# Restaging of the last expert layer's software pipeline: transpose copy-out, SiLU, and the order of TensorE stages

A Trainium2 kernel in raw Bass, reviewed for correctness before it was run.

## The reference

~~~python
import numpy as np
import jax
import jax.numpy as jnp
def _softmax(x, axis=-1):
    return jax.nn.softmax(x, axis=axis)
def _gelu(x):
    return jax.nn.gelu(x, approximate=True)
def _silu(x):
    return jax.nn.silu(x)
def _sigmoid(x):
    return jax.nn.sigmoid(x)
def _layernorm(x, axis=-1, eps=1e-05):
    m = jnp.mean(x, axis=axis, keepdims=True)
    v = jnp.var(x, axis=axis, keepdims=True)
    return (x - m) / jnp.sqrt(v + eps)
def _scatter_add(tgt, idx, src, axis=0):
    return tgt.at[idx].add(src)
def _segment_sum(src, seg, n):
    return jax.ops.segment_sum(src, seg, n)
kernel_name = 'mk_adj_ffn_d2_adj_r2_dc3b48'
def setup_inputs(seed: int=0):
    np.random.seed(seed)
    _w = jnp.asarray
    def _rec_inputs():
        import jax
        import jax.numpy as jnp
        _gk = jax.random.key(seed)
        x = 7.22e-05 + 1 * jax.random.normal(jax.random.fold_in(_gk, 1), (32, 256, 128), jnp.float32)
        _a = jax.random.bernoulli(jax.random.fold_in(_gk, 2), 0.015625, (32, 256, 256))
        _a = jnp.logical_or(_a, jnp.swapaxes(_a, -1, -2))
        _a = jnp.logical_or(_a, jnp.eye(256, dtype=bool))
        _af = _a.astype(jnp.float32)
        _af = _af * jax.random.uniform(jax.random.fold_in(_gk, 3), (32, 256, 256), jnp.float32, 0.05, 1)
        adj = _af
        return (x, adj)
    x, adj = _rec_inputs()
    def _L0_gnn_setup():
        import jax, jax.numpy as jnp
        import numpy as np
        B, K, H = (32, 512, 128)
        LN_EPS = 1e-05
        def layer_norm(x, gamma, beta):
            mu = jnp.mean(x, axis=-1, keepdims=True)
            var = jnp.mean(jnp.square(x - mu), axis=-1, keepdims=True)
            return (x - mu) * jax.lax.rsqrt(var + LN_EPS) * gamma + beta
        key = jax.random.key(seed)
        k1, k2, k3, k4 = jax.random.split(key, 4)
        x = jax.random.normal(k1, (B, K, H), dtype=jnp.float32)
        adj = jax.random.uniform(k2, (B, K, K), dtype=jnp.float32)
        s = 1.0 / np.sqrt(H)
        W_rel = jax.random.normal(k3, (H, H), dtype=jnp.float32) * s
        b_rel = jnp.zeros((H,), dtype=jnp.float32)
        W_root = jax.random.normal(k4, (H, H), dtype=jnp.float32) * s
        ln_gamma = jnp.ones((H,), dtype=jnp.float32)
        ln_beta = jnp.zeros((H,), dtype=jnp.float32)
        return {'x': x, 'adj': adj, 'W_rel': W_rel, 'b_rel': b_rel, 'W_root': W_root, 'ln_gamma': ln_gamma, 'ln_beta': ln_beta}
    _L0_gnn_all = _L0_gnn_setup()
    _L0_gnn_in = {k: v for k, v in _L0_gnn_all.items() if k in ('W_rel', 'b_rel', 'W_root', 'ln_gamma', 'ln_beta')}
    del _L0_gnn_all
    def _L0_ffn_setup():
        import math
        import jax, jax.numpy as jnp
        import numpy as np
        CAPACITY_FACTOR = 1.25
        TOP_K = 2
        LN_EPS = 1e-05
        def _layer_norm(x, gamma, beta):
            mu = jnp.mean(x, axis=-1, keepdims=True)
            var = jnp.var(x, axis=-1, keepdims=True)
            return (x - mu) * jax.lax.rsqrt(var + LN_EPS) * gamma + beta
        key = jax.random.key(seed)
        ks = jax.random.split(key, 4)
        B, S, D, F, E = (8, 2048, 128, 256, 8)
        x = jax.random.normal(ks[0], (B, S, D), dtype=jnp.float32)
        Wr = jax.random.normal(ks[1], (D, E), dtype=jnp.float32) / np.sqrt(D)
        br = jnp.zeros((E,), jnp.float32)
        W1 = jax.random.normal(ks[2], (E, D, F), dtype=jnp.float32) / np.sqrt(D)
        b1 = jnp.zeros((E, F), jnp.float32)
        W2 = jax.random.normal(ks[3], (E, F, D), dtype=jnp.float32) / np.sqrt(F)
        b2 = jnp.zeros((E, D), jnp.float32)
        gamma = jnp.ones((D,), jnp.float32)
        beta = jnp.zeros((D,), jnp.float32)
        return {'x': x, 'Wr': Wr, 'br': br, 'W1': W1, 'b1': b1, 'W2': W2, 'b2': b2, 'gamma': gamma, 'beta': beta}
    _L0_ffn_all = _L0_ffn_setup()
    _L0_ffn_in = {k: v for k, v in _L0_ffn_all.items() if k in ('Wr', 'br', 'W1', 'b1', 'W2', 'b2', 'gamma', 'beta')}
    del _L0_ffn_all
    def _L1_gnn_setup():
        import jax, jax.numpy as jnp
        import numpy as np
        B, N, D = (4, 2048, 128)
        DENSITY = 0.02
        key = jax.random.key(seed)
        kx, ka1, ka2, kwt, kbt, kwh, kth = jax.random.split(key, 7)
        x = jax.random.normal(kx, (B, N, D), dtype=jnp.float32)
        mask = jax.random.uniform(ka1, (B, N, N)) < DENSITY
        vals = jax.random.uniform(ka2, (B, N, N), dtype=jnp.float32)
        adj = jnp.where(mask, vals, 0.0).astype(jnp.float32)
        s = 0.02
        W_t = s * jax.random.normal(kwt, (D, D), dtype=jnp.float32)
        b_t = s * jax.random.normal(kbt, (D,), dtype=jnp.float32)
        W_h = s * jax.random.normal(kwh, (D, D), dtype=jnp.float32)
        theta = s * jax.random.normal(kth, (D, D), dtype=jnp.float32)
        return {'x': x, 'adj': adj, 'W_t': W_t, 'b_t': b_t, 'W_h': W_h, 'theta': theta}
    _L1_gnn_all = _L1_gnn_setup()
    _L1_gnn_in = {k: v for k, v in _L1_gnn_all.items() if k in ('W_t', 'b_t', 'W_h', 'theta')}
    del _L1_gnn_all
    def _L1_ffn_setup():
        import jax, jax.numpy as jnp
        import numpy as np
        N_EXPERTS = 8
        TOP_K = 2
        key = jax.random.key(seed)
        ks = jax.random.split(key, 5)
        B, T, C, E, H = (8, 1024, 128, 8, 341)
        scale = 1.0 / np.sqrt(C)
        return {'x': jax.random.normal(ks[0], (B, T, C), dtype=jnp.float32), 'router_w': jax.random.normal(ks[1], (E, C), dtype=jnp.float32) * scale, 'w1': jax.random.normal(ks[2], (E, H, C), dtype=jnp.float32) * scale, 'w2': jax.random.normal(ks[3], (E, C, H), dtype=jnp.float32) * (1.0 / np.sqrt(H)), 'w3': jax.random.normal(ks[4], (E, H, C), dtype=jnp.float32) * scale}
    _L1_ffn_all = _L1_ffn_setup()
    _L1_ffn_in = {k: v for k, v in _L1_ffn_all.items() if k in ('router_w', 'w1', 'w2', 'w3')}
    del _L1_ffn_all
    return {'x': x, 'adj': adj, 'L0_gnn_W_rel': _L0_gnn_in['W_rel'], 'L0_gnn_b_rel': _L0_gnn_in['b_rel'], 'L0_gnn_W_root': _L0_gnn_in['W_root'], 'L0_gnn_ln_gamma': _L0_gnn_in['ln_gamma'], 'L0_gnn_ln_beta': _L0_gnn_in['ln_beta'], 'L0_ffn_Wr': _L0_ffn_in['Wr'], 'L0_ffn_br': _L0_ffn_in['br'], 'L0_ffn_W1': _L0_ffn_in['W1'], 'L0_ffn_b1': _L0_ffn_in['b1'], 'L0_ffn_W2': _L0_ffn_in['W2'], 'L0_ffn_b2': _L0_ffn_in['b2'], 'L0_ffn_gamma': _L0_ffn_in['gamma'], 'L0_ffn_beta': _L0_ffn_in['beta'], 'L1_gnn_W_t': _L1_gnn_in['W_t'], 'L1_gnn_b_t': _L1_gnn_in['b_t'], 'L1_gnn_W_h': _L1_gnn_in['W_h'], 'L1_gnn_theta': _L1_gnn_in['theta'], 'L1_ffn_router_w': _L1_ffn_in['router_w'], 'L1_ffn_w1': _L1_ffn_in['w1'], 'L1_ffn_w2': _L1_ffn_in['w2'], 'L1_ffn_w3': _L1_ffn_in['w3']}
def reference(x, adj, L0_gnn_W_rel, L0_gnn_b_rel, L0_gnn_W_root, L0_gnn_ln_gamma, L0_gnn_ln_beta, L0_ffn_Wr, L0_ffn_br, L0_ffn_W1, L0_ffn_b1, L0_ffn_W2, L0_ffn_b2, L0_ffn_gamma, L0_ffn_beta, L1_gnn_W_t, L1_gnn_b_t, L1_gnn_W_h, L1_gnn_theta, L1_ffn_router_w, L1_ffn_w1, L1_ffn_w2, L1_ffn_w3):
    import jax
    import jax.numpy as jnp
    def _L0_gnn_ref(x, adj, W_rel, b_rel, W_root, ln_gamma, ln_beta):
        import jax, jax.numpy as jnp
        import numpy as np
        B, K, H = (32, 512, 128)
        LN_EPS = 1e-05
        def layer_norm(x, gamma, beta):
            mu = jnp.mean(x, axis=-1, keepdims=True)
            var = jnp.mean(jnp.square(x - mu), axis=-1, keepdims=True)
            return (x - mu) * jax.lax.rsqrt(var + LN_EPS) * gamma + beta
        h = layer_norm(x, ln_gamma, ln_beta)
        agg = jnp.einsum('bij,bjh->bih', adj, h)
        conv = jnp.einsum('bkh,ho->bko', agg, W_rel) + b_rel + jnp.einsum('bkh,ho->bko', h, W_root)
        return x + jax.nn.relu(conv)
    def _L0_ffn_ref(x, Wr, br, W1, b1, W2, b2, gamma, beta):
        import math
        import jax, jax.numpy as jnp
        import numpy as np
        CAPACITY_FACTOR = 1.25
        TOP_K = 2
        LN_EPS = 1e-05
        def _layer_norm(x, gamma, beta):
            mu = jnp.mean(x, axis=-1, keepdims=True)
            var = jnp.var(x, axis=-1, keepdims=True)
            return (x - mu) * jax.lax.rsqrt(var + LN_EPS) * gamma + beta
        B, S, D = x.shape
        E = Wr.shape[1]
        N = B * S
        K = TOP_K
        logits = jnp.mean(x, axis=1) @ Wr + br
        routing_weights = jax.nn.softmax(logits, axis=-1)
        capacity = float(math.ceil(N * CAPACITY_FACTOR / E))
        expected_loads = routing_weights.sum(axis=0) * (N / B)
        scale = jnp.where(expected_loads > capacity, capacity / expected_loads, 1.0)
        routing_weights = jax.nn.softmax(routing_weights * scale, axis=-1)
        rw_tok = jnp.broadcast_to(routing_weights[:, None, :], (B, S, E)).reshape(N, E)
        top_w, top_i = jax.lax.top_k(rw_tok, K)
        top_w = jax.nn.softmax(top_w, axis=-1)
        xf = x.reshape(N, D)
        h = jax.nn.gelu(jnp.einsum('nd,edf->enf', xf, W1) + b1[:, None, :], approximate=False)
        y = jnp.einsum('enf,efd->end', h, W2) + b2[:, None, :]
        w_dense = jnp.zeros((N, E), x.dtype).at[jnp.arange(N)[:, None], top_i].add(top_w)
        out = jnp.einsum('ne,end->nd', w_dense, y).reshape(B, S, D)
        out = _layer_norm(out + x, gamma, beta)
        return out
    def _L1_gnn_ref(x, adj, W_t, b_t, W_h, theta):
        import jax, jax.numpy as jnp
        import numpy as np
        B, N, D = (4, 2048, 128)
        DENSITY = 0.02
        in_degrees = jnp.sum(adj, axis=-1)
        norm = jnp.power(in_degrees + 1e-06, -0.5)[..., None]
        f_hom = jnp.einsum('bnd,de->bne', x, theta) * norm
        f_hom = jnp.einsum('bnm,bmd->bnd', adj, f_hom) * norm
        f_het = jnp.einsum('bnd,de->bne', x, W_h)
        gate = jax.nn.sigmoid(jnp.einsum('bnd,de->bne', x, W_t) + b_t)
        out = gate * f_hom + (1.0 - gate) * f_het
        return jax.nn.elu(out)
    def _L1_ffn_ref(x, router_w, w1, w2, w3):
        import jax, jax.numpy as jnp
        import numpy as np
        N_EXPERTS = 8
        TOP_K = 2
        B, T, C = x.shape
        flat = x.reshape(-1, C)
        logits = flat @ router_w.T
        probs = jax.nn.softmax(logits, axis=-1)
        topk_probs, topk_idx = jax.lax.top_k(probs, TOP_K)
        topk_probs = topk_probs / (jnp.sum(topk_probs, axis=-1, keepdims=True) + 1e-09)
        onehot = jax.nn.one_hot(topk_idx, N_EXPERTS, dtype=flat.dtype)
        gates = jnp.einsum('nk,nke->ne', topk_probs, onehot)
        h1 = jnp.einsum('nc,ehc->neh', flat, w1)
        h3 = jnp.einsum('nc,ehc->neh', flat, w3)
        h = jax.nn.silu(h1) * h3
        y = jnp.einsum('neh,ech->nec', h, w2)
        out = jnp.einsum('ne,nec->nc', gates, y)
        return out.reshape(B, T, C)
    x = x + _L0_gnn_ref(_layernorm(x, axis=-1), adj, L0_gnn_W_rel, L0_gnn_b_rel, L0_gnn_W_root, L0_gnn_ln_gamma, L0_gnn_ln_beta)
    x = x + _L0_ffn_ref(_layernorm(x, axis=-1), L0_ffn_Wr, L0_ffn_br, L0_ffn_W1, L0_ffn_b1, L0_ffn_W2, L0_ffn_b2, L0_ffn_gamma, L0_ffn_beta)
    x = x + _L1_gnn_ref(_layernorm(x, axis=-1), adj, L1_gnn_W_t, L1_gnn_b_t, L1_gnn_W_h, L1_gnn_theta)
    x = x + _L1_ffn_ref(_layernorm(x, axis=-1), L1_ffn_router_w, L1_ffn_w1, L1_ffn_w2, L1_ffn_w3)
    return x
_drawn_inputs = setup_inputs
def setup_inputs(seed=0):
    import zlib
    import numpy as np
    out = dict(_drawn_inputs(seed))
    spreads = {'L0_gnn_b_rel': (0.0, 0.1),
     'L0_gnn_ln_gamma': (1.0, 0.2),
     'L0_gnn_ln_beta': (0.0, 0.1),
     'L0_ffn_br': (0.0, 0.1),
     'L0_ffn_b1': (0.0, 0.468),
     'L0_ffn_b2': (0.0, 0.365),
     'L0_ffn_gamma': (1.0, 0.2),
     'L0_ffn_beta': (0.0, 0.1)}
    factors = {'L1_gnn_W_t': 8.0, 'L1_gnn_b_t': 64.0, 'L1_gnn_theta': 3.286}
    for name, (base, spread) in spreads.items():
        noise = np.random.default_rng([zlib.crc32(name.encode()), seed]).standard_normal(out[name].shape)
        drawn = base * np.exp(spread * noise) if base else spread * noise
        out[name] = jnp.asarray(drawn.astype(out[name].dtype))
    for name, factor in factors.items():
        out[name] = (out[name] * factor).astype(out[name].dtype)
    return out
~~~

## The kernel before

This version passed the check below.

Parts that the change does not touch are left out, as marked.

~~~python
import concourse.bass as bass
from concourse import mybir
from contextlib import ExitStack
P = 128
UNROLL = 4
PEEL = 12
LN_EPS = 1e-5
DEG_EPS = 1e-6
def pipeline(eng, count, lag, step, peel=PEEL):
    whole = count // UNROLL
    for n in range(peel):
        step(n, n % UNROLL)
    with eng.Fori(peel // UNROLL, whole) as g:
        for u in range(UNROLL):
            step(g * UNROLL + u, u)
    for n in range(whole * UNROLL, count + lag):
        step(n, n % UNROLL)
def live(n, lag, count):
    return not isinstance(n, int) or 0 <= n - lag < count
def reused(eng, done, m, depth, per=1):
    if not isinstance(m, int) or m >= depth:
        eng.wait_ge(done, (m - depth + 1) * per)
def build(nc, x, adj, W_rel, b_rel, W_root, g_gamma, g_beta, Wr, br, W1, b1, W2, b2, f_gamma, f_beta,
          W_t, b_t, W_h, theta, router_w, w1, w2, w3, out):
    F32 = mybir.dt.float32
    ACT = mybir.ActivationFunctionType
    ALU = mybir.AluOpType
    AX = mybir.AxisListType
    B, S, D = x.shape
    T = S // P
    NT = B * T
    E, _, F = W1.shape
    FC = F // P
    K = 2
    H = w1.shape[1]
    HC = -(-H // P)
    HL = H - (HC - 1) * P
    NG = NT * K + E
    ROW = D + 4
    NOWHERE = 1.0e6
    CAPACITY = float(-(-B * S * 5 // (4 * E)))
    ctx = ExitStack()
    with ctx:
        def sb(name, shape, dt=F32):
            return ctx.enter_context(nc.sbuf_tensor(name, shape, dt))
        def pb(name, shape):
            return ctx.enter_context(nc.psum_tensor(name, shape, F32))
        def sem(name):
            return ctx.enter_context(nc.semaphore(name))
        def dram(name, shape, dt=F32):
            return nc.dram_tensor(name, shape, dt, kind="Internal").ap()
        adjT_dram = dram("adjT_dram", (B, P, T * S))
        X = sb("X", [P, NT, D])
# ... lines 54 to 57 left out
        rstd1 = sb("rstd1", [P, NT])
        ident = sb("ident", [P, P])
        hold = sb("hold", [1, 1])
        half = sb("half", [P, NT])
        NROW = 2 + 16 + 8
# ... lines 63 to 86 left out
        norm = sb("norm", [P, NT])
        w1T = sb("w1T", [D, E, H])
        w3T = sb("w3T", [D, E, H])
        w2T = sb("w2T", [P, E, HC, D])
        bias3 = sb("bias3", [P, NT])
        rstd3 = sb("rstd3", [P, NT])
        tri = sb("tri", [P, P])
        etab = sb("etab", [P, NG])
        etab_i = sb("etab_i", [1, NG], mybir.dt.int32)
        gidx = sb("gidx", [P, NG])
        tok_id = sb("tok_id", [P, NT])
        pad_row = sb("pad_row", [P, ROW])
        slots_dram = dram("slots_dram", (NG * P, ROW))
        y_dram = dram("y_dram", (K * NT * P, D))
        dispatch_i = sb("dispatch_i", [P, 4, K], mybir.dt.int32)
        scatter_i = sb("scatter_i", [P, 4], mybir.dt.int32)
        isk1 = sb("isk1", [P, 4, 1])
        gate = sb("gate", [P, NG])
        dest = sb("dest", [P, NG])
        padd = sb("padd", [P, 2])
        W1b = sb("W1b", [P, 4, K, F])
# ... lines 108 to 112 left out
        AJ = sb("AJ", [P, 4, T, S])
        AT = sb("AT", [P, 4, T, S])
# ... lines 115 to 131 left out
        PS = pb("PS", [P, 8, 512])
# ... lines 133 to 148 left out
        SR = NT * E
        R = [b2flat[:, SR * (i + 1):SR * (i + 2)].rearrange("p (t e) -> p t e", e=E) for i in range(7)]
# ... lines 151 to 162 left out
        XR = carve(4, ROW)
        XS = carve(4, ROW)
        xsT = carve(2, P)
        sg = carve(2, H)
        hh = carve(2, HC * P)
        hhT = carve(2, HC, P)
        YS = carve(4, D)
        pay = carve(NT, 4)
        slot_f = carve(NT, K)
        slot_i = carve(NT, K).bitcast(mybir.dt.int32)
        v_ = [carve(NT) for _ in range(8)]
        etmp = carve(NG, E)
        cnt = [carve(E) for _ in range(6)]
        cnt_i = carve(E).bitcast(mybir.dt.int32)
# ... lines 177 to 187 left out
        ab_a = sem("ab_a"); nb1 = sem("nb1"); f_nb = sem("f_nb"); c_nb = sem("c_nb"); c_nb3 = sem("c_nb3"); z_rdy = sem("z_rdy"); xx_rdy = sem("xx_rdy")
        z_ps = sem("z_ps"); hT_rdy = sem("hT_rdy"); hr_ps = sem("hr_ps"); hr_rdy = sem("hr_rdy")
        cv_ps = sem("cv_ps"); cv_bias = sem("cv_bias"); cv_read = sem("cv_read"); x1_rdy = sem("x1_rdy"); stat1 = sem("stat1"); q1_rdy = sem("q1_rdy"); pow1 = sem("pow1")
        xp_rdy = sem("xp_rdy"); xp_ps = sem("xp_ps"); xp_sb = sem("xp_sb")
        s_cst = sem("s_cst"); rlink = sem("rlink"); r_g = sem("r_g"); r_lg = sem("r_lg"); r_sub = sem("r_sub"); r_exp = sem("r_exp")
        r_wd8 = sem("r_wd8"); r_b2 = sem("r_b2"); r_b2w = sem("r_b2w"); r_b2d = sem("r_b2d"); r_b2b = sem("r_b2b"); r_done = sem("r_done"); r_eidx = sem("r_eidx")
        w_in = [sem(f"w_in{i}") for i in range(4)]
        f_h = sem("f_h"); f_g = sem("f_g"); f_y = sem("f_y"); f_xn = sem("f_xn"); f_xb = sem("f_xb"); f_xbeta = sem("f_xbeta")
        f_sum = sem("f_sum"); f_st = sem("f_st"); f_q = sem("f_q"); f_pow = sem("f_pow"); f_n = sem("f_n"); f_gm = sem("f_gm"); x2_rdy = sem("x2_rdy")
        s_wc = sem("s_wc"); c_deg = sem("c_deg"); c_norm = sem("c_norm")
        ws_in = [sem(f"ws_in{i}") for i in range(4)]
        wp_ps = sem("wp_ps"); wp_sb = sem("wp_sb")
        at_in = [sem(f"at_in{i}") for i in range(4)]
        c_st = sem("c_st"); c_q = sem("c_q"); c_pow = sem("c_pow"); c_z = sem("c_z"); c_zt = sem("c_zt"); c_xT = sem("c_xT"); c_p = sem("c_p")
        c_f1 = sem("c_f1"); c_pr = sem("c_pr"); c_hom = sem("c_hom"); c_o = sem("c_o"); c_mn = sem("c_mn"); c_exp = sem("c_exp")
        c_t2 = sem("c_t2"); x3_rdy = sem("x3_rdy"); c_st3 = sem("c_st3"); c_q3 = sem("c_q3"); c_pow3 = sem("c_pow3"); c_z3 = sem("c_z3"); c_z3t = sem("c_z3t"); c_x3T = sem("c_x3T")
        c_lgp = sem("c_lgp"); c_lg = sem("c_lg")
        qlink = sem("qlink"); q_sub = sem("q_sub"); q_exp = sem("q_exp"); q_M = sem("q_M"); q_rank = sem("q_rank"); q_read = sem("q_read"); q_done = sem("q_done")
        pad_out = sem("pad_out"); p_held = sem("p_held"); d_pad = sem("d_pad")
        d_row = sem("d_row"); d_sc = [sem(f"d_sc{i}") for i in range(4)]
        e_in = [sem(f"e_in{i}") for i in range(4)]
        e_xt = sem("e_xt"); e_xT = sem("e_xT"); e_is = sem("e_is"); e_gate = sem("e_gate"); e_dest = sem("e_dest"); e_h = sem("e_h"); e_silu = sem("e_silu"); e_hh = sem("e_hh")
        e_ht = sem("e_ht"); e_hT = sem("e_hT"); e_y = sem("e_y"); e_ys = sem("e_ys"); e_sc = [sem(f"e_sc{i}") for i in range(4)]
        o_in = [sem(f"o_in{i}") for i in range(4)]; o_b = sem("o_b"); o_out = [sem(f"o_out{i}") for i in range(4)]
        block = ctx.enter_context(nc.Block())
        L_Z, L_ZT, L_AT, L_HREL, L_CONV, L_X1, L_XP, L_XPT = 1, 2, 3, 3, 4, 5, 6, 7
        LAG1 = L_XPT
        L_Y, L_SUM, L_N, L_X2 = 1, 2, 3, 4
        LAG3 = L_X2
        M_Z, M_ZT, M_P, M_PR, M_HOM, M_O, M_X3, M_Z3, M_Z3T, M_LG, M_LGC = 1, 2, 3, 4, 5, 6, 7, 8, 9, 10, 11
        LAG4 = M_LGC
        N_XT, N_H, N_MUL, N_HT, N_Y, N_SC = 1, 2, 3, 4, 5, 6
        @block.sync
        def _(sp):
            sp.dma_start(rows[0:1, :], g_gamma.rearrange("(a c) -> a c", a=1)).then_inc(s_row, 16)
            sp.dma_start(rows[1:2, :], g_beta.rearrange("(a c) -> a c", a=1)).then_inc(s_row, 16)
            sp.dma_start(rows[2:18, :], b1.rearrange("e (f c) -> (e f) c", c=D)).then_inc(s_row, 16)
            sp.dma_start(rows[18:26, :], router_w).then_inc(s_row, 16)
            def load(n, u):
                if live(n, 0, B):
                    reused(sp, q_rdy, n, 4, per=3)
                    sp.dma_start(tokens(X, n), x[bass.ds(n, 1)].rearrange("o (t p) c -> p (o t) c", p=P)).then_inc(x_in[u], 16)
                    reused(sp, at_ps, n, 4)
                    sp.dma_start(AJ[:, u], adj[bass.ds(n, 1)].rearrange("o (t p) j -> p (o t) j", p=P)).then_inc(adj_in[u], 16)
                    if isinstance(n, int) and n == 1:
                        sp.dma_start(Wr_sb[:], Wr).then_inc(s_cst, 16)
                        for i, w in enumerate((theta, W_h, W_t)):
                            sp.dma_start(Wc[:, i], w).then_inc(s_wc, 16)
                        sp.dma_start(bt_row[:], b_t.rearrange("(a c) -> a c", a=1)).then_inc(s_wc, 16)
                        sp.dma_start(br_b[:], br.rearrange("(a c) -> a c", a=1).to_broadcast([P, E])).then_inc(s_cst, 16)
                        sp.dma_start(b2_sb[:], b2).then_inc(s_cst, 16)
                        sp.dma_start(fgam[:], f_gamma.rearrange("(a c) -> a c", a=1).to_broadcast([P, D])).then_inc(s_cst, 16)
                        sp.dma_start(fbet[:], f_beta.rearrange("(a c) -> a c", a=1).to_broadcast([P, D])).then_inc(s_cst, 16)
                    if isinstance(n, int) and n == 0:
                        sp.dma_start(Wg[:, 0], W_rel).then_inc(s_wg, 16)
                        sp.dma_start(Wg[:, 1], W_root).then_inc(s_wg, 16)
                        sp.dma_start(brel[:], b_rel.rearrange("(a c) -> a c", a=1).to_broadcast([P, D])).then_inc(s_wg, 16)
            pipeline(sp, B, 0, load)
            sp.wait_ge(r_b2w, 1)
            sp.dma_start(b2w_dram, b2w[:]).then_inc(r_b2d, 16)
            sp.wait_ge(r_b2d, 16)
            sp.dma_start(b2b[:].rearrange("p b c -> p (b c)"), b2w_dram.rearrange("b c -> (b c)").unsqueeze(0).to_broadcast([P, B * D])).then_inc(r_b2b, 16)
            sp.wait_ge(r_eidx, 1)
            def load_experts(n, u):
                if live(n, 0, B):
                    reused(sp, f_y, n, 4)
                    for k in range(K):
                        e = sp.value_load(eidx[0:1, bass.ds(n, 1), k:k + 1].rearrange("p b k -> p (b k)"), min_val=0, max_val=E - 1)
                        sp.dma_start(W1b[:, u, k], W1[bass.ds(e, 1)].rearrange("o d f -> d (o f)")).then_inc(w_in[u], 16)
                        sp.dma_start(W2b[:, u, k], W2[bass.ds(e, 1)].rearrange("o (c p) d -> p (o c) d", p=P)).then_inc(w_in[u], 16)
# ... lines 258 to 264 left out
            def load_raw(n, u):
# ... lines 266 to 269 left out
                for i, w in enumerate((w1, w3)):
                    dst = w_stage[:, u % 2, i * HC * P:(i + 1) * HC * P].rearrange("p (c d) -> p c d", c=HC)
                    sp.dma_start(dst[:, 0:HC - 1], w[one, 0:(HC - 1) * P].rearrange("o (c p) d -> p (o c) d", p=P)).then_inc(ws_in[u], 16)
                    sp.dma_start(dst[0:HL, HC - 1], w[one, (HC - 1) * P:H].rearrange("o p d -> (o p) d")).then_inc(ws_in[u], 16)
                sp.dma_start(w2_stage[:, u % 2, 0:H], w2[one].rearrange("o d h -> (o d) h")).then_inc(ws_in[u], 16)
            pipeline(sp, E, 0, load_raw, peel=4)
            for u in range(4):
                sp.wait_ge(d_sc[u], 16 * K * (NT // 4))
            def load_slots(n, u):
                reused(sp, e_gate, n, 4, per=2)
                reused(sp, e_xt, n, 4)
                sp.dma_start(XS[:, u], slots_dram[bass.ds(n * P, P)]).then_inc(e_in[u], 16)
            pipeline(sp, NG, 0, load_slots, peel=4)
            for u in range(4):
                sp.wait_ge(e_sc[u], 16 * (NG // 4))
            def load_y(n, u):
                if live(n, 0, NT // 4):
# ... lines 287 to 292 left out
        def _(gp):
            gp.memset(ident[:], 0.0).then_inc(s_ones, 1)
            gp.memset(half[:], -0.5).then_inc(s_ones, 1)
            gp.memset(hrel[:, :, :, D:D + 1], 1.0).then_inc(s_ones, 1)
            gp.memset(ones[:], 1.0).then_inc(s_ones, 1)
            gp.memset(one_S[:], 1.0 / S).then_inc(s_ones, 1)
            gp.iota(rank_e[:], pattern=[[-1, E]], base=E, channel_multiplier=0, allow_small_or_imprecise_dtypes=True).then_inc(s_ones, 1)
            gp.wait_ge(s_ones, 6)
            gp.memset(pad_row[:], 0.0).then_inc(pad_out, 1)
# ... lines 302 to 304 left out
            gp.memset(padd[:], 0.0).then_inc(pad_out, 1)
            gp.iota(gidx[:], pattern=[[1, NG]], base=0, channel_multiplier=0, allow_small_or_imprecise_dtypes=True).then_inc(pad_out, 1)
            gp.iota(tok_id[:], pattern=[[P, NT]], base=0, channel_multiplier=1, allow_small_or_imprecise_dtypes=True).then_inc(pad_out, 1)
            gp.affine_select(out=tri[:], in_=ones[:], compare_op=ALU.is_gt, fill=0.0, base=0,
                             pattern=[[1, P]], channel_multiplier=-1).then_inc(pad_out, 1)
            gp.affine_select(out=ident[:], in_=ident[:], compare_op=ALU.not_equal, fill=1.0, base=0,
                             pattern=[[-1, P]], channel_multiplier=1).then_inc(s_id, 1)
            def step(n, u):
# ... lines 313 to 370 left out
            def give(n, u):
                m = n - N_SC
                if live(n, N_SC, NG):
                    v = (u - N_SC) % 4
                    gp.wait_ge(e_dest, m + 1)
                    held(e_ys, m + 1, NT + m)
                    gp.indirect_dma_start(y_dram, bass.IndirectOffsetOnAxis(ap=scatter_i[:, v:v + 1].bitcast(mybir.dt.uint32), axis=0),
                                          YS[:, v], None, bounds_check=K * NT * P - 1, oob_is_err=False).then_inc(e_sc[v], 16)
            pipeline(gp, NG, N_SC, give)
        @block.scalar
        def _(act):
# ... lines 382 to 431 left out
            act.wait_ge(pad_out, 4)
            act.dma_start(slots_dram.rearrange("(g p) c -> p g c", p=P), pad_row[:].unsqueeze(1).to_broadcast([P, NG, ROW])).then_inc(d_pad, 16)
            act.wait_ge(r_sub, 1)
            act.activation(rt[2], rt[1], ACT.Exp).then_inc(r_exp, 1)
# ... lines 436 to 489 left out
                    last.then_inc(c_z3, 1)
                m = n - M_Z
                if live(n, M_Z, B):
                    v = (u - M_Z) % 4
                    act.wait_ge(c_nb, m + 1)
                    reused(act, c_zt, m, 2)
                    for t in range(T):
                        last = act.activation(z[:, v % 2, t], tile(X, m * T + t), ACT.Identity, scale=q[:, v, 0, t:t + 1], bias=nb[:, v, t:t + 1])
                    last.then_inc(c_z, 1)
                m = n - M_Z3T
                if live(n, M_Z3T, B):
                    act.wait_ge(c_z3t, m + 1)
                    reused(act, c_lgp, m, 2)
                    act.activation(xp[:, (u - M_Z3T) % 2].rearrange("p t c -> p (t c)"), ps[1][:, 0:S], ACT.Copy).then_inc(c_x3T, 1)
                m = n - M_ZT
                if live(n, M_ZT, B):
                    act.wait_ge(c_zt, m + 1)
                    reused(act, c_p, m, 2)
                    act.activation(hT[:, (u - M_ZT) % 2], ps[0][:, 0:S], ACT.Copy).then_inc(c_xT, 1)
            pipeline(act, B, LAG4, gnn1, peel=16)
            act.wait_ge(q_sub, 1)
            act.activation(R[1], R[0], ACT.Exp).then_inc(q_exp, 1)
            def turned(n, u):
                act.wait_ge(wp_ps, n + 1)
                e = bass.ds(n, 1)
                act.activation(w1T[:, e], ps[3][:, 0:H].unsqueeze(1), ACT.Copy)
                act.activation(w3T[:, e], ps[4][:, 0:H].unsqueeze(1), ACT.Copy)
                act.activation(w2T[:, e, 0:HC - 1].rearrange("p o c d -> p (o c) d"), ps[5][:, 0:(HC - 1) * D].rearrange("p (c d) -> p c d", d=D), ACT.Copy)
                act.activation(w2T[0:HL, e, HC - 1], ps[5][0:HL, (HC - 1) * D:HC * D].unsqueeze(1), ACT.Copy).then_inc(wp_sb, 1)
            pipeline(act, E, 0, turned, peel=4)
            def ffn1(n, u):
                m = n - N_Y
                if live(n, N_Y, NG):
                    v = (u - N_Y) % 4
                    act.wait_ge(e_y, m + 1)
                    act.wait_ge(e_gate, (m + 1) * 2)
                    if not isinstance(m, int) or m >= 4:
                        act.wait_ge(e_sc[v], (m - v) * 4)
                    act.activation(YS[:, v], ps[6 + v % 2][:, 0:D], ACT.Copy, scale=gate[:, bass.ds(m, 1)]).then_inc(e_ys, 1)
                m = n - N_HT
                if live(n, N_HT, NG):
                    v = (u - N_HT) % 4
                    act.wait_ge(e_ht, m + 1)
                    reused(act, e_y, m, 2)
                    act.activation(hhT[:, v % 2].rearrange("p c s -> p (c s)"), ps[5][:, 0:HC * P], ACT.Copy).then_inc(e_hT, 1)
                m = n - N_H
                if live(n, N_H, NG):
                    v = (u - N_H) % 4
                    act.wait_ge(e_h, m + 1)
                    reused(act, e_hh, m, 2)
                    act.activation(sg[:, v % 2], ps[1 + v % 2][:, 0:H], ACT.Silu).then_inc(e_silu, 1)
            pipeline(act, NG, N_SC, ffn1)
            def store(n, u):
                act.wait_ge(o_b, n * 2 + 2)
                act.dma_start(out[bass.ds(n * 2, 2)].rearrange("b (t p) c -> p (b t) c", p=P), ya[:, u].rearrange("p (t c) -> p t c", c=D)).then_inc(o_out[u], 16)
            pipeline(act, NT // 4, 0, store, peel=4)
            for u in range(4):
                act.wait_ge(o_out[u], 16 * (NT // 16))
        @block.vector
        def _(dve):
            def held(done, value):
                dve.wait_ge(done, value)
                dve.memset(hold[:], 0.0)
            dve.wait_ge(s_ones, 6)
            dve.wait_ge(s_wg, 48)
            def var_of(v):
                return v[:, :, 1:2].rearrange("p t o -> p (t o)")
            def mean_of(v):
                return v[:, :, 0:1].rearrange("p t o -> p (t o)")
            def step(n, u):
                m = n - L_X1
                new, old = live(n, 0, B), live(n, L_X1, B)
                v = (u - L_X1) % 4
                pc = ps_cv[v % 2].rearrange("p (t c) -> p t c", t=T)
                if old:
                    dve.wait_ge(cv_ps, m + 1)
                    dve.tensor_tensor(cv[:, v % 2], pc[:, :, 0:D], brel[:].unsqueeze(1).to_broadcast([P, T, D]), ALU.add).then_inc(cv_bias, 1)
                if new:
                    held(x_in[u], (n - u) * 4 + 16)
                    for t in range(T):
                        dve.bn_stats(st[:, u % 2, t], tile(X, n * T + t)).then_inc(stat, 1)
                if old:
# ... lines 572 to 660 left out
            link(dve.tensor_tensor(rt[4], rt[4], rt[5], ALU.add))
            link(dve.tensor_tensor(rt[5][0:E], rt[4][0:E], ident[0:E, 0:E].unsqueeze(1).to_broadcast([E, B, E]), ALU.mult))
            dve.tensor_reduce(wd8[:], rt[5][0:E], AX.X, ALU.add).then_inc(r_wd8, 1)
            b1c = cols[:, 2:18].rearrange("p (e c) -> p c e", c=FC)
# ... lines 665 to 801 left out
            qlink_(dve.tensor_tensor(R[5], R[6], R[5], ALU.subtract))
            last_t = R[6][:, NT - 1:NT].rearrange("p o e -> p (o e)")
            qlink_(dve.tensor_scalar(cnt[0], last_t, float(P - 1), None, ALU.add))
            qlink_(dve.tensor_copy(cnt_i, cnt[0]))
            qlink_(dve.tensor_scalar(cnt_i, cnt_i, P.bit_length() - 1, None, ALU.logical_shift_right))
            qlink_(dve.tensor_copy(cnt[1], cnt_i))
            qlink_(dve.tensor_tensor_scan(cnt[2], ones[:, 0:E], cnt[1], 0.0, ALU.mult, ALU.add))
            qlink_(dve.tensor_tensor(cnt[3], cnt[2], cnt[1], ALU.subtract))
            qlink_(dve.tensor_scalar(cnt[4], cnt[3], float(P), None, ALU.mult))
            qlink_(dve.tensor_tensor(etmp, oe(gidx[:], NG), ot(cnt[2], NG), ALU.is_ge))
            qlink_(dve.tensor_reduce(etab[:], etmp, AX.X, ALU.add))
            qlink_(dve.tensor_scalar(etab[:], etab[:], float(E - 1), None, ALU.min))
            qlink_(dve.tensor_copy(etab_i[:], etab[0:1, :]))
            qlink_(dve.tensor_tensor(R[5], R[5], ot(cnt[4]), ALU.add))
            qlink_(dve.tensor_tensor(R[5], ps[0][:, 0:NT * E].rearrange("p (t e) -> p t e", e=E), R[5], ALU.add))
            for k in range(K):
                qlink_(dve.tensor_tensor(R[6], R[5], hot[k], ALU.mult))
                qlink_(dve.tensor_reduce(v_[k], R[6], AX.X, ALU.add))
                qlink_(dve.tensor_copy(col(slot_i, k), v_[k]))
            dve.memset(hold[:], 0.0).then_inc(q_done, 1)
            def rows_out(n, u):
                if not isinstance(n, int) or n >= 4:
                    dve.wait_ge(d_sc[u], (n - u) * 4 * K)
                one = bass.ds(n, 1)
                dve.tensor_scalar(XR[:, u, 0:D], tile(X, n), rstd3[:, one], bias3[:, one], ALU.mult, ALU.add)
                dve.tensor_scalar(XR[:, u, D:ROW], pay[:, one].rearrange("p o c -> p (o c)"), 1.0, None, ALU.mult)
                dve.tensor_copy(dispatch_i[:, u], slot_i[:, one].rearrange("p o k -> p (o k)")).then_inc(d_row, 1)
            dve.memset(hh[:, :, H:HC * P], 0.0).then_inc(qlink, 1)
            qlinks[0] += 1
            pipeline(dve, NT, 0, rows_out, peel=4)
            def ffn1(n, u):
                m = n - N_XT
                if live(n, N_XT, NG):
                    v = (u - N_XT) % 4
                    dve.wait_ge(e_xt, m + 1)
                    reused(dve, e_h, m, 2)
                    dve.tensor_copy(xsT[:, v % 2], ps[0][:, 0:P]).then_inc(e_xT, 1)
                    dve.tensor_scalar(isk1[:, v], XS[:, v, D + 2:D + 3], etab[:, bass.ds(m, 1)], None, ALU.is_equal).then_inc(e_is, 1)
                m = n - N_MUL
                if live(n, N_MUL, NG):
                    v = (u - N_MUL) % 4
                    dve.wait_ge(e_silu, m + 1)
                    reused(dve, e_ht, m, 2)
                    dve.tensor_tensor(hh[:, v % 2, 0:H], ps[3 + v % 2][:, 0:H], sg[:, v % 2], ALU.mult).then_inc(e_hh, 1)
                m = n - N_XT
                if live(n, N_XT, NG):
                    v = (u - N_XT) % 4
                    dve.wait_ge(e_is, m + 1)
                    dve.scalar_tensor_tensor(gate[:, bass.ds(m, 1)], isk1[:, v], XS[:, v, D + 1:D + 2], XS[:, v, D:D + 1], ALU.mult, ALU.add).then_inc(e_gate, 1)
                    dve.scalar_tensor_tensor(dest[:, bass.ds(m, 1)], isk1[:, v], -float(NT * P), XS[:, v, D + 3:D + 4], ALU.mult, ALU.add).then_inc(e_gate, 1)
                m = n - N_Y
                if live(n, N_Y, NG):
                    v = (u - N_Y) % 4
                    if not isinstance(m, int) or m >= 4:
                        dve.wait_ge(e_sc[v], (m - v) * 4)
                    dve.tensor_scalar(scatter_i[:, v:v + 1], dest[:, bass.ds(m, 1)], 1.0, None, ALU.mult).then_inc(e_dest, 1)
            pipeline(dve, NG, N_SC, ffn1)
            def last_sum(n, u):
                dve.wait_ge(o_in[u], (n - u) * 8 + 32)
                dve.tensor_tensor(ybb[:, u], ybb[:, u], ya[:, u], ALU.add).then_inc(o_b, 1)
                dve.wait_ge(o_b, n * 2 + 1)
                dve.tensor_tensor(ya[:, u], ybb[:, u], X[:, bass.ds(n * 4, 4), :].rearrange("p t c -> p (t c)"), ALU.add).then_inc(o_b, 1)
            pipeline(dve, NT // 4, 0, last_sum, peel=4)
        @block.tensor
        def _(pe):
            pe.wait_ge(s_id, 1)
            pe.wait_ge(s_row, 64)
            pe.transpose(ps_z[0][:, 0:NROW], rows[:], ident[0:NROW, 0:NROW]).then_inc(s_colp, 1)
            pe.wait_ge(s_col, 1)
            pe.wait_ge(s_wg, 48)
            def step(n, u):
                m = n - L_XPT
                if live(n, L_XPT, B):
                    v = (u - L_XPT) % 4
                    pe.wait_ge(xp_rdy, m + 1)
                    reused(pe, xp_sb, m, 1)
                    for t in range(T):
                        last = pe.transpose(ps_xp[:, t * P:(t + 1) * P], xp[:, v % 2, t], ident[:])
                    last.then_inc(xp_ps, 1)
                m = n - L_CONV
                if live(n, L_CONV, B):
# ... lines 883 to 886 left out
                    for t in range(T):
                        acc = ps_cv[v % 2][:, t * S:t * S + D + 1]
                        for j in range(T):
                            pe.matmul(acc, AT[:, v, j, t * P:(t + 1) * P], hrel[:, v % 2, j], start=(j == 0), stop=False)
                        last = pe.matmul(ps_cv[v % 2][:, t * S:t * S + D], hT[:, v, t * P:(t + 1) * P], Wg[:, 1], start=False, stop=True)
                    last.then_inc(cv_ps, 1)
                m = n - L_ZT
                if live(n, L_ZT, B):
# ... lines 895 to 897 left out
                    for t in range(T):
                        last = pe.transpose(ps_z[v % 2][:, t * P:(t + 1) * P], z[:, v % 2, t], ident[:])
                    last.then_inc(z_ps, 1)
                m = n - L_AT
                if live(n, L_AT, B):
# ... lines 903 to 905 left out
                    for i in range(T):
                        for j in range(T):
                            last = pe.transpose(ps_at[v % 2][:, j * S + i * P:j * S + (i + 1) * P], AJ[:, v, i, j * P:(j + 1) * P], ident[:])
                    last.then_inc(at_ps, 1)
                m = n - L_HREL
                if live(n, L_HREL, B):
# ... lines 912 to 914 left out
                    for t in range(T):
                        last = pe.matmul(ps_hr[:, t * D:(t + 1) * D], hT[:, v, t * P:(t + 1) * P], Wg[:, 0], start=True, stop=True)
                    last.then_inc(hr_ps, 1)
            pipeline(pe, B, LAG1, step)
            pe.wait_ge(r_g, 1)
            pe.matmul(ps[0][:, 0:B * E], one_S[:], rt[0].rearrange("p b e -> p (b e)"), start=True, stop=True).then_inc(r_lg, 1)
            pe.wait_ge(r_wd8, 1)
            pe.matmul(ps[1][0:B, 0:D], wd8[:], b2_sb[:], start=True, stop=True).then_inc(r_b2, 1)
            pe.wait_ge(r_b2w, 1)
            pe.wait_ge(cv_read, B)
            def ffn0(n, u):
                if live(n, 0, B):
                    pe.wait_ge(w_in[u], (n - u) * 16 + 64)
                    reused(pe, f_g, n, 2, per=K * FC)
                    for k in range(K):
                        for c in range(FC):
                            last = pe.matmul(ps[(u % 2) * K + k][:, c * S:(c + 1) * S], W1b[:, u, k, c * P:(c + 1) * P], X0T[:, bass.ds(n * S, S)], start=True, stop=True)
                        last.then_inc(f_h, 1)
                m = n - L_Y
# ... lines 934 to 946 left out
            def gnn1(n, u):
                m = n - M_ZT
                if live(n, M_ZT, B):
# ... lines 950 to 952 left out
                    for t in range(T):
                        last = pe.transpose(ps[0][:, t * P:(t + 1) * P], z[:, v % 2, t], ident[:])
                    last.then_inc(c_zt, 1)
                m = n - M_Z3T
                if live(n, M_Z3T, B):
# ... lines 958 to 960 left out
                    for t in range(T):
                        last = pe.transpose(ps[1][:, t * P:(t + 1) * P], x0[:, v % 2, t], ident[:])
                    last.then_inc(c_z3t, 1)
                m = n - M_HOM
# ... lines 965 to 974 left out
                if live(n, M_LG, B):
# ... lines 976 to 978 left out
                    for t in range(T):
                        last = pe.matmul(ps[7][:, t * E:(t + 1) * E], xp[:, v % 2, t], cols[:, 18:26], start=True, stop=True)
                    last.then_inc(c_lgp, 1)
                m = n - M_P
                if live(n, M_P, B):
                    v = (u - M_P) % 4
                    pp = PS[:, 2 + 2 * (v % 2):4 + 2 * (v % 2)]
                    pe.wait_ge(c_xT, m + 1)
                    reused(pe, c_pr, m, 2)
                    for t in range(T):
                        pe.matmul(pp[:, t, 0:3 * D], hT[:, v % 2, t * P:(t + 1) * P], Wc[:].rearrange("p a c -> p (a c)"), start=True, stop=False)
                        last = pe.matmul(pp[:, t, 2 * D:3 * D], ones[0:1, :], bt_row[:], start=False, stop=True)
                    last.then_inc(c_p, 1)
            pipeline(pe, B, LAG4, gnn1, peel=16)
            pe.wait_ge(q_M, 1)
            pe.matmul(ps[0][:, 0:NT * E], tri[:], R[4].rearrange("p t e -> p (t e)"), start=True, stop=True)
            pe.matmul(ps[2][:, 0:NT * E], ones[:], R[4].rearrange("p t e -> p (t e)"), start=True, stop=True).then_inc(q_rank, 1)
            def turn(n, u):
                pe.wait_ge(ws_in[u], (n - u) * 20 + 80)
                reused(pe, wp_sb, n, 1)
                for i in range(2):
                    for c in range(HC):
                        h = P if c < HC - 1 else HL
                        pe.transpose(ps[3 + i][:, c * P:c * P + h], w_stage[0:h, u % 2, (i * HC + c) * P:(i * HC + c + 1) * P], ident[0:h, 0:h])
                for c in range(HC):
                    h = P if c < HC - 1 else HL
                    last = pe.transpose(ps[5][0:h, c * D:(c + 1) * D], w2_stage[:, u % 2, c * P:c * P + h], ident[:])
                last.then_inc(wp_ps, 1)
            pipeline(pe, E, 0, turn, peel=4)
            pe.wait_ge(q_done, 1)
            pe.wait_ge(wp_sb, E)
            def ffn1(n, u):
                m = n - N_H
                if live(n, N_H, NG):
                    v = (u - N_H) % 4
                    e = pe.value_load(etab_i[0:1, bass.ds(m, 1)], min_val=0, max_val=E - 1)
                    pe.wait_ge(e_xT, m + 1)
                    reused(pe, e_silu, m, 2)
                    reused(pe, e_hh, m, 2)
                    pe.matmul(ps[1 + v % 2][:, 0:H], xsT[:, v % 2], w1T[:, bass.ds(e, 1)].rearrange("p o h -> p (o h)"), start=True, stop=True)
                    pe.matmul(ps[3 + v % 2][:, 0:H], xsT[:, v % 2], w3T[:, bass.ds(e, 1)].rearrange("p o h -> p (o h)"), start=True, stop=True).then_inc(e_h, 1)
                m = n - N_HT
                if live(n, N_HT, NG):
                    v = (u - N_HT) % 4
                    pe.wait_ge(e_hh, m + 1)
                    reused(pe, e_hT, m, 1)
                    for c in range(HC):
                        last = pe.transpose(ps[5][:, c * P:(c + 1) * P], hh[:, v % 2, c * P:(c + 1) * P], ident[:])
                    last.then_inc(e_ht, 1)
                m = n - N_XT
                if live(n, N_XT, NG):
                    v = (u - N_XT) % 4
                    pe.wait_ge(e_in[v], (m - v) * 4 + 16)
                    reused(pe, e_xT, m, 1)
                    pe.transpose(ps[0][:, 0:P], XS[:, v, 0:D], ident[:]).then_inc(e_xt, 1)
                m = n - N_Y
                e = pe.value_load(etab_i[0:1, bass.ds(m, 1)], min_val=0, max_val=E - 1) if live(n, N_Y, NG) else None
                if live(n, N_Y, NG):
                    v = (u - N_Y) % 4
                    pe.wait_ge(e_hT, m + 1)
                    reused(pe, e_ys, m, 2)
                    for c in range(HC):
                        h = P if c < HC - 1 else HL
                        last = pe.matmul(ps[6 + v % 2][:, 0:D], hhT[0:h, v % 2, c], w2T[0:h, bass.ds(e, 1), c].rearrange("p o d -> p (o d)"), start=(c == 0), stop=(c == HC - 1))
                    last.then_inc(e_y, 1)
            pipeline(pe, NG, N_SC, ffn1)
_INS = ['x', 'adj', 'L0_gnn_W_rel', 'L0_gnn_b_rel', 'L0_gnn_W_root', 'L0_gnn_ln_gamma', 'L0_gnn_ln_beta', 'L0_ffn_Wr',
        'L0_ffn_br', 'L0_ffn_W1', 'L0_ffn_b1', 'L0_ffn_W2', 'L0_ffn_b2', 'L0_ffn_gamma', 'L0_ffn_beta', 'L1_gnn_W_t',
        'L1_gnn_b_t', 'L1_gnn_W_h', 'L1_gnn_theta', 'L1_ffn_router_w', 'L1_ffn_w1', 'L1_ffn_w2', 'L1_ffn_w3']
def kernel(**inputs):
    import numpy as _np
    import concourse.bacc as _bacc
    from concourse import mybir as _mybir
    from concourse.bass_utils import run_bass_kernel_spmd as _run
    nc = _bacc.Bacc("TRN2", target_bir_lowering=False, num_devices=1)
    arrays, args = {}, []
    for name in _INS:
        a = _np.ascontiguousarray(inputs[name])
        arrays[f"in_{name}"] = a
        args.append(nc.dram_tensor(f"in_{name}", a.shape, _mybir.dt.from_np(a.dtype), kind="ExternalInput").ap())
    args.append(nc.dram_tensor("out", inputs['x'].shape, _mybir.dt.float32, kind="ExternalOutput").ap())
    build(nc, *args)
    r = _run(nc, [arrays], core_ids=[0])
    return r.results[0]["out"]
~~~

## The change

The grouped expert loop `ffn1` is rebalanced so that each engine begins a trip with work whose inputs were finished on the previous trip. VectorE's copy of the transposed tokens and the gate/destination arithmetic move to a new lag, `N_XC = 2`. ScalarE's SiLU moves to `N_MUL` at the head of its trip, and TensorE now runs Y, HT, H, XT. The aim is that TensorE starts with matmuls that are already ready while VectorE drains the transpose. Buffers, semaphores and arithmetic stay the same.

~~~diff
--- before.py
+++ after.py
@@ -215,9 +215,9 @@
         L_Y, L_SUM, L_N, L_X2 = 1, 2, 3, 4
         LAG3 = L_X2
         M_Z, M_ZT, M_P, M_PR, M_HOM, M_O, M_X3, M_Z3, M_Z3T, M_LG, M_LGC = 1, 2, 3, 4, 5, 6, 7, 8, 9, 10, 11
         LAG4 = M_LGC
-        N_XT, N_H, N_MUL, N_HT, N_Y, N_SC = 1, 2, 3, 4, 5, 6
+        N_XT, N_XC, N_H, N_MUL, N_HT, N_Y, N_SC = 1, 2, 2, 3, 4, 5, 6
         @block.sync
         def _(sp):
             sp.dma_start(rows[0:1, :], g_gamma.rearrange("(a c) -> a c", a=1)).then_inc(s_row, 16)
             sp.dma_start(rows[1:2, :], g_beta.rearrange("(a c) -> a c", a=1)).then_inc(s_row, 16)
@@ -517,8 +517,14 @@
                 act.activation(w2T[:, e, 0:HC - 1].rearrange("p o c d -> p (o c) d"), ps[5][:, 0:(HC - 1) * D].rearrange("p (c d) -> p c d", d=D), ACT.Copy)
                 act.activation(w2T[0:HL, e, HC - 1], ps[5][0:HL, (HC - 1) * D:HC * D].unsqueeze(1), ACT.Copy).then_inc(wp_sb, 1)
             pipeline(act, E, 0, turned, peel=4)
             def ffn1(n, u):
+                m = n - N_MUL
+                if live(n, N_MUL, NG):
+                    v = (u - N_MUL) % 4
+                    act.wait_ge(e_h, m + 1)
+                    reused(act, e_hh, m, 2)
+                    act.activation(sg[:, v % 2], ps[1 + v % 2][:, 0:H], ACT.Silu).then_inc(e_silu, 1)
                 m = n - N_Y
                 if live(n, N_Y, NG):
                     v = (u - N_Y) % 4
                     act.wait_ge(e_y, m + 1)
@@ -531,14 +537,8 @@
                     v = (u - N_HT) % 4
                     act.wait_ge(e_ht, m + 1)
                     reused(act, e_y, m, 2)
                     act.activation(hhT[:, v % 2].rearrange("p c s -> p (c s)"), ps[5][:, 0:HC * P], ACT.Copy).then_inc(e_hT, 1)
-                m = n - N_H
-                if live(n, N_H, NG):
-                    v = (u - N_H) % 4
-                    act.wait_ge(e_h, m + 1)
-                    reused(act, e_hh, m, 2)
-                    act.activation(sg[:, v % 2], ps[1 + v % 2][:, 0:H], ACT.Silu).then_inc(e_silu, 1)
             pipeline(act, NG, N_SC, ffn1)
             def store(n, u):
                 act.wait_ge(o_b, n * 2 + 2)
                 act.dma_start(out[bass.ds(n * 2, 2)].rearrange("b (t p) c -> p (b t) c", p=P), ya[:, u].rearrange("p (t c) -> p t c", c=D)).then_inc(o_out[u], 16)
@@ -829,11 +829,11 @@
             dve.memset(hh[:, :, H:HC * P], 0.0).then_inc(qlink, 1)
             qlinks[0] += 1
             pipeline(dve, NT, 0, rows_out, peel=4)
             def ffn1(n, u):
-                m = n - N_XT
-                if live(n, N_XT, NG):
-                    v = (u - N_XT) % 4
+                m = n - N_XC
+                if live(n, N_XC, NG):
+                    v = (u - N_XC) % 4
                     dve.wait_ge(e_xt, m + 1)
                     reused(dve, e_h, m, 2)
                     dve.tensor_copy(xsT[:, v % 2], ps[0][:, 0:P]).then_inc(e_xT, 1)
                     dve.tensor_scalar(isk1[:, v], XS[:, v, D + 2:D + 3], etab[:, bass.ds(m, 1)], None, ALU.is_equal).then_inc(e_is, 1)
@@ -842,11 +842,11 @@
                     v = (u - N_MUL) % 4
                     dve.wait_ge(e_silu, m + 1)
                     reused(dve, e_ht, m, 2)
                     dve.tensor_tensor(hh[:, v % 2, 0:H], ps[3 + v % 2][:, 0:H], sg[:, v % 2], ALU.mult).then_inc(e_hh, 1)
-                m = n - N_XT
-                if live(n, N_XT, NG):
-                    v = (u - N_XT) % 4
+                m = n - N_XC
+                if live(n, N_XC, NG):
+                    v = (u - N_XC) % 4
                     dve.wait_ge(e_is, m + 1)
                     dve.scalar_tensor_tensor(gate[:, bass.ds(m, 1)], isk1[:, v], XS[:, v, D + 1:D + 2], XS[:, v, D:D + 1], ALU.mult, ALU.add).then_inc(e_gate, 1)
                     dve.scalar_tensor_tensor(dest[:, bass.ds(m, 1)], isk1[:, v], -float(NT * P), XS[:, v, D + 3:D + 4], ALU.mult, ALU.add).then_inc(e_gate, 1)
                 m = n - N_Y
@@ -1007,31 +1007,8 @@
             pipeline(pe, E, 0, turn, peel=4)
             pe.wait_ge(q_done, 1)
             pe.wait_ge(wp_sb, E)
             def ffn1(n, u):
-                m = n - N_H
-                if live(n, N_H, NG):
-                    v = (u - N_H) % 4
-                    e = pe.value_load(etab_i[0:1, bass.ds(m, 1)], min_val=0, max_val=E - 1)
-                    pe.wait_ge(e_xT, m + 1)
-                    reused(pe, e_silu, m, 2)
-                    reused(pe, e_hh, m, 2)
-                    pe.matmul(ps[1 + v % 2][:, 0:H], xsT[:, v % 2], w1T[:, bass.ds(e, 1)].rearrange("p o h -> p (o h)"), start=True, stop=True)
-                    pe.matmul(ps[3 + v % 2][:, 0:H], xsT[:, v % 2], w3T[:, bass.ds(e, 1)].rearrange("p o h -> p (o h)"), start=True, stop=True).then_inc(e_h, 1)
-                m = n - N_HT
-                if live(n, N_HT, NG):
-                    v = (u - N_HT) % 4
-                    pe.wait_ge(e_hh, m + 1)
-                    reused(pe, e_hT, m, 1)
-                    for c in range(HC):
-                        last = pe.transpose(ps[5][:, c * P:(c + 1) * P], hh[:, v % 2, c * P:(c + 1) * P], ident[:])
-                    last.then_inc(e_ht, 1)
-                m = n - N_XT
-                if live(n, N_XT, NG):
-                    v = (u - N_XT) % 4
-                    pe.wait_ge(e_in[v], (m - v) * 4 + 16)
-                    reused(pe, e_xT, m, 1)
-                    pe.transpose(ps[0][:, 0:P], XS[:, v, 0:D], ident[:]).then_inc(e_xt, 1)
                 m = n - N_Y
                 e = pe.value_load(etab_i[0:1, bass.ds(m, 1)], min_val=0, max_val=E - 1) if live(n, N_Y, NG) else None
                 if live(n, N_Y, NG):
                     v = (u - N_Y) % 4
@@ -1040,8 +1017,31 @@
                     for c in range(HC):
                         h = P if c < HC - 1 else HL
                         last = pe.matmul(ps[6 + v % 2][:, 0:D], hhT[0:h, v % 2, c], w2T[0:h, bass.ds(e, 1), c].rearrange("p o d -> p (o d)"), start=(c == 0), stop=(c == HC - 1))
                     last.then_inc(e_y, 1)
+                m = n - N_HT
+                if live(n, N_HT, NG):
+                    v = (u - N_HT) % 4
+                    pe.wait_ge(e_hh, m + 1)
+                    reused(pe, e_hT, m, 1)
+                    for c in range(HC):
+                        last = pe.transpose(ps[5][:, c * P:(c + 1) * P], hh[:, v % 2, c * P:(c + 1) * P], ident[:])
+                    last.then_inc(e_ht, 1)
+                m = n - N_H
+                if live(n, N_H, NG):
+                    v = (u - N_H) % 4
+                    e = pe.value_load(etab_i[0:1, bass.ds(m, 1)], min_val=0, max_val=E - 1)
+                    pe.wait_ge(e_xT, m + 1)
+                    reused(pe, e_silu, m, 2)
+                    reused(pe, e_hh, m, 2)
+                    pe.matmul(ps[1 + v % 2][:, 0:H], xsT[:, v % 2], w1T[:, bass.ds(e, 1)].rearrange("p o h -> p (o h)"), start=True, stop=True)
+                    pe.matmul(ps[3 + v % 2][:, 0:H], xsT[:, v % 2], w3T[:, bass.ds(e, 1)].rearrange("p o h -> p (o h)"), start=True, stop=True).then_inc(e_h, 1)
+                m = n - N_XT
+                if live(n, N_XT, NG):
+                    v = (u - N_XT) % 4
+                    pe.wait_ge(e_in[v], (m - v) * 4 + 16)
+                    reused(pe, e_xT, m, 1)
+                    pe.transpose(ps[0][:, 0:P], XS[:, v, 0:D], ident[:]).then_inc(e_xt, 1)
             pipeline(pe, NG, N_SC, ffn1)
 _INS = ['x', 'adj', 'L0_gnn_W_rel', 'L0_gnn_b_rel', 'L0_gnn_W_root', 'L0_gnn_ln_gamma', 'L0_gnn_ln_beta', 'L0_ffn_Wr',
         'L0_ffn_br', 'L0_ffn_W1', 'L0_ffn_b1', 'L0_ffn_W2', 'L0_ffn_b2', 'L0_ffn_gamma', 'L0_ffn_beta', 'L1_gnn_W_t',
         'L1_gnn_b_t', 'L1_gnn_W_h', 'L1_gnn_theta', 'L1_ffn_router_w', 'L1_ffn_w1', 'L1_ffn_w2', 'L1_ffn_w3']
~~~

## The check

The check is the build for the chip, then a run in the instruction-level simulator with its race detector on. The run must end, and the outputs must be finite and agree with the reference within bounds. The ways it can end:

A. it passes
B. a data race: two accesses to the same memory (SBUF, PSUM or DRAM) that nothing orders, a PSUM bank conflict among them
C. a semaphore race: a wait that different increments can meet, or an increment or clear that is not ordered with a wait and can change what the wait sees
D. deadlock or hang: instructions wait on each other for ever, whether the build finds the cycle, the simulator stops, or the run times out
E. NaN or inf turns up in an output or on the way
F. wrong values: finite, but they differ from the reference by more than the check allows
G. a read of memory that was never written or still holds another tile's data, or an access out of bounds
H. the build refuses the kernel: no space, an operand or instruction that the hardware rules do not allow, or a check of the builder such as low-precision accumulation
I. the chip stops the program with an error

## The review, before the run

Sizes: B=32, T=2, NT=64, NG=136, H=341, HC=3. Trips run n=0..141, with 12 peeled trips in front and 136..141 as the tail.

**Deadlock.** Per trip n:
- PE runs Y(n-5), HT(n-4), H(n-2), XT(n-1).
- DVE runs copy(n-2), MUL(n-3), gate/dest(n-2), scatter index(n-5).
- ACT runs SiLU(n-3), Y(n-5), HT(n-4).

PE's Y and HT need only trip n-1 work. Copy(n-2) needs XT from PE trip n-1. H(n-2) and XT(n-1) need that copy. SiLU(n-3) needs H from PE trip n-1. MUL(n-3) needs SiLU of the same trip. There is no cycle. ACT's actual sequence is unchanged, only rotated.

**PSUM and double buffers.**
- `ps[0]`: `reused(pe, e_xT, m, 1)` against the `e_xt` wait. Safe.
- `xsT`: `reused(dve, e_h, m, 2)`. Safe.
- `ps[1..4]`: H waits on both `e_silu` and `e_hh` at depth 2. MUL reaches `e_h` through `e_silu`. Safe.
- `sg`, `hh`, `ps[5]`, `hhT`, `ps[6..7]`: each keeps its own wait. Safe.
- Slot parity: every `v` equals m mod 4, including `(u - N_XC) % 4` and SiLU's `(u - N_MUL) % 4`.
- `XS`: the reload waits on `e_gate` (two per group) and `e_xt`, so the later reads are covered.

**Semaphores.** Increments per group are unchanged and each counter keeps one producer. `e_in[v]` and `e_sc[v]` still have one DMA in flight per slot.

**Same-engine dependencies on VectorE.** The kernel puts a semaphore between dependent VectorE operations (`qlink_`, `e_is`, `o_b`). The Trainium skill's VectorE page says program order alone does not make a same-engine read-after-write safe.

`isk1` is covered by `dve.wait_ge(e_is, m + 1)`.

`dest` has no wait of its own. `dest[:, m]` is written in the gate stage, and the same engine reads it in `dve.tensor_scalar(scatter_i[:, v:v + 1], dest[:, bass.ds(m, 1)], ...)`. DVE never waits on `e_gate`, so the ordering must come indirectly:
- In steady state, the `e_is` wait of a later trip covers it, because that increment comes from an instruction after the `dest` write.
- For the last group, m=135, no later `e_is` wait exists.

Before the change:
- `dest(135)` was written in DVE trip 136, ahead of scatter index(131) in the same trip.
- The read in trip 140 waits `e_sc[3] >= (135-3)*4 = 528`, which is 33 DMAs and means give(131) is done.
- Give(131) waited for `e_dest >= 132`, the increment of scatter index(131), which follows `dest(135)`. The write was therefore ordered, with nothing to spare.

After the change:
- `dest(135)` is written in trip 137, after that trip's `e_is` wait.
- The read is still in trip 140 behind `e_sc[3] >= 528`, which reaches back only to the end of DVE trip 136.
- MUL(135) in trip 138 waits on SiLU(135) and HT(133). Those reach copy(135) and MUL(133), both before the write.
- The `e_sc` waits of scatter indices 132, 133 and 134 reach back further still.
- No wait on DVE therefore follows the completion of `dest(135)`. Only program order remains, with scatter index(132), MUL(135), scatter index(133) and scatter index(134) in between.

Group 134 is still covered, by trip 137's `e_is`. One pair is exposed. The value would almost certainly be right in time, but a detector that works from waits should report it. This read deserves the least trust.

**Layouts and numerics.** Operands, shapes, scales and accumulate flags are the same as before. `hh`'s padding columns are still zeroed before the loop. The last live copy is n=137, inside the tail range. Nothing new is read unwritten.

The open point is whether the detector accepts same-engine order across four intervening instructions. The kernel's many self-waits suggest it does not.

Chances: A 38%, B 52%, C 2%, D 3%, E 0.5%, F 2%, G 1%, H 1%, I 0.5%.

Forecast: B

## The result

The version failed with a data race.

~~~text
RaceCondition: Single-core race (core 0)
READ(dest) without proper synchronization with prior op WRITE(dest) which is DVE instruction #2904, but this READ is only synchronized with DVE instructions through #2901.
Prior Instruction I-7005 : DVE TensorScalarPtr out=[dt.float32@dest_set+135:[[136, 128], [1, 1]]] in=[dt.float32@isk1_set+3:[[4, 128], [1, 1]], -8192, dt.float32@X0T_set+1055:[[8192, 128], [1, 1]]] op0=AluOpType.mult reverse0=False op1=AluOpType.add reverse1=False apply_transpose=False is_tensor_scalar_addr=False is_scalar_tensor_tensor=True is_tensor_tensor_scan=False negate_second_output=False  update:S[e_gate]++1
Current Instruction I-7016 : DVE TensorScalarPtr wait:S[e_sc3]>=528 out=[dt.int32@scatter_i_set+3:[[4, 128], [1, 1]]] in=[dt.float32@dest_set+135:[[136, 128], [1, 1]], 1] op0=AluOpType.mult reverse0=False op1=AluOpType.bypass reverse1=False apply_transpose=False is_tensor_scalar_addr=False is_scalar_tensor_tensor=False is_tensor_tensor_scan=False negate_second_output=False  update:S[e_dest]++1
~~~

## The repair

A later version passed the same check. Against the failing version:

~~~diff
--- before.py
+++ after.py
@@ -848,18 +848,19 @@
                     v = (u - N_XC) % 4
                     dve.wait_ge(e_is, m + 1)
                     dve.scalar_tensor_tensor(gate[:, bass.ds(m, 1)], isk1[:, v], XS[:, v, D + 1:D + 2], XS[:, v, D:D + 1], ALU.mult, ALU.add).then_inc(e_gate, 1)
                     dve.scalar_tensor_tensor(dest[:, bass.ds(m, 1)], isk1[:, v], -float(NT * P), XS[:, v, D + 3:D + 4], ALU.mult, ALU.add).then_inc(e_gate, 1)
                 m = n - N_Y
                 if live(n, N_Y, NG):
                     v = (u - N_Y) % 4
                     if not isinstance(m, int) or m >= 4:
                         dve.wait_ge(e_sc[v], (m - v) * 4)
+                    dve.wait_ge(e_gate, (m + 1) * 2)
                     dve.tensor_scalar(scatter_i[:, v:v + 1], dest[:, bass.ds(m, 1)], 1.0, None, ALU.mult).then_inc(e_dest, 1)
             pipeline(dve, NG, N_SC, ffn1)
             def last_sum(n, u):
                 dve.wait_ge(o_in[u], (n - u) * 8 + 32)
                 dve.tensor_tensor(ybb[:, u], ybb[:, u], ya[:, u], ALU.add).then_inc(o_b, 1)
                 dve.wait_ge(o_b, n * 2 + 1)
                 dve.tensor_tensor(ya[:, u], ybb[:, u], X[:, bass.ds(n * 4, 4), :].rearrange("p t c -> p (t c)"), ALU.add).then_inc(o_b, 1)
             pipeline(dve, NT // 4, 0, last_sum, peel=4)
         @block.tensor
~~~

## Why

The fault is a read of `dest` on VectorE whose ordering after the write, for the last group, rested on other engines' waits. The change moved the write one trip later, out of their reach. The pair is the write

`dve.scalar_tensor_tensor(dest[:, bass.ds(m, 1)], isk1[:, v], -float(NT * P), ...).then_inc(e_gate, 1)`

and the read

`dve.tensor_scalar(scatter_i[:, v:v + 1], dest[:, bass.ds(m, 1)], 1.0, None, ALU.mult).then_inc(e_dest, 1)`.

VectorE has no wait of its own on `e_gate` in the failing loop. The message names column `dest_set+135`, slot `scatter_i_set+3` and `S[e_sc3]>=528`. With NG = 136 that is the last group, m = 135: v = 3 and (135 − 3) × 4 = 528.

**Inner groups.** With `N_XC = 2`, `dest(m)` is written in trip m+2. Trip m+3 waits for the `e_is` increment of the next group. That instruction follows `dest(m)` in program order, so the wait covers `dest(m)` before the read in trip m+5.

**Last group.** `dest(135)` is written in trip 137. Trip 138 has no `N_XC` stage, because 138 − 2 = 136 is not live. The waits left before the read in trip 140 reach these points:

- The read's own `e_sc[3] >= 528` means 33 scatters in slot 3, up to give(131). That waited for `e_dest >= 132`, the scatter index of group 131, in VectorE trip 136.
- MUL(135) in trip 138 waits on `e_silu`, which leads back to copy(135), and on `e_ht >= 134`, which leads back to MUL(133). Both precede the write.
- The scatter indices of groups 132, 133 and 134 wait for give(128), give(129) and give(130).
- The `e_is` wait of trip 137 covers `isk1(135)`, issued before the write.

The last of these sets the frontier. Counting VectorE datapath instructions back from `dest(135)` as #2904 gives gate(135) #2903, MUL(134) #2902 and `isk1(135)` #2901. That matches "only synchronized with DVE instructions through #2901". The tool does not print what #2901 is, nor whether separate waits are numbered, so this match is a count and not a reading.

**Before the change.** `dest(135)` was written in trip 136, ahead of scatter index 131 in the same trip. The same `e_sc[3] >= 528` then led back past the write. The order held through a slot-reuse wait, and only just.

**The repair.** One line, `dve.wait_ge(e_gate, (m + 1) * 2)`, stands directly before the read. `e_gate` is raised twice per group, by `gate` and then `dest`, and in the loop only by VectorE. For m = 135 the value is 272, which the increment attached to `dest(135)` brings about. This is a direct wait on the producer, so it cures the missing order and does not merely silence the check. It cannot deadlock, since the producer stands earlier in the same queue. For inner groups it repeats an order that already held. The `e_sc` wait stays and still guards reuse of `scatter_i`.

The repair keeps `N_XC`, the moved SiLU and the new TensorE order, so none of those needed undoing. Putting only the gate/destination block back at `N_XT` would not do: its `dve.wait_ge(e_is, m + 1)` would then stand ahead of the `isk1` instruction that raises `e_is`, in the same queue, and VectorE would wait for ever (by the code, not run).

## On a chip

Harm on a chip looks unlikely, though nothing was run on one: a stale `dest` could send the last group's rows to wrong rows of `y_dram`. The Trainium skill's VectorE page says program order alone does not make a same-engine read-after-write safe, but it also measured that one intervening VectorE operation removed the stale read, and here four stand between. That measurement covers other instruction pairs, so it makes harm unlikely without guaranteeing safety.

## The review in hindsight

The forecast was right, and so was the place. The deciding step was to ask which wait orders each VectorE read after VectorE's own write, and then to work the last group separately: "For the last group, m=135, no later `e_is` wait exists." Turning `e_sc[3] >= 528` into 33 scatters, then into give(131) and scatter index 131, showed why the old lag was covered and the new one was not.

It left one question open, "whether the detector accepts same-engine order across four intervening instructions", and kept 38% on a pass for it. The kernel's own `dve.wait_ge(e_is, m + 1)` and `dve.wait_ge(o_b, n * 2 + 1)`, both VectorE waiting on itself, were good grounds for more confidence. The review also named the end of trip 136 as the reach of `e_sc` without saying that trip 137's `e_is` wait reaches a little further. Neither point changes the conclusion.

## What to carry to other kernels

When a pipeline stage moves to another lag, list for each value read on the engine that wrote it the wait that puts the write before the read, and recompute it at the new lag. Do the last trips by hand: a stage that stops being live takes its waits with it, so an order that later trips supply can vanish for the final items alone. Where the order comes only through a slot-reuse wait that leads through other engines, add a wait on the producer's own semaphore and keep the reuse wait; in this kernel the version with that one added line passed the check.
